# A change to a kernel

A Trainium2 kernel in raw Bass. Each change is traced through the code before it is run; then its result is given, and at the end why.

## The inputs

The reference program's inputs, by name, type and shape:

~~~text
x: float32 [1250, 512]
src: int32 [20000]
dst: int32 [20000]
edge_attr_4: float32 [20000, 4]
edge_attr_8: float32 [20000, 8]
L0_gnn_Wq: float32 [512, 512]
L0_gnn_Wk: float32 [512, 512]
L0_gnn_Wv: float32 [512, 512]
L0_gnn_Wo: float32 [512, 512]
L0_gnn_ln1_g: float32 [512]
L0_gnn_ln1_b: float32 [512]
L0_gnn_ln2_g: float32 [512]
L0_gnn_ln2_b: float32 [512]
L0_gnn_W1: float32 [512, 256]
L0_gnn_b1: float32 [256]
L0_gnn_W2: float32 [256, 512]
L0_gnn_b2: float32 [512]
L0_ffn_gate_w: float32 [8, 512]
L0_ffn_gate_b: float32 [8]
L0_ffn_w1: float32 [8, 512, 2048]
L0_ffn_b1: float32 [8, 2048]
L0_ffn_w2: float32 [8, 2048, 512]
L0_ffn_b2: float32 [8, 512]
L1_gnn_W_up0: float32 [128, 128]
L1_gnn_W_up1: float32 [128, 128]
L1_gnn_W_mlp1: float32 [8, 64]
L1_gnn_W_mlp2: float32 [64, 64]
L1_gnn_W_mlp3: float32 [64, 64]
L1_gnn_W_mlp4: float32 [64, 512]
L1_gnn_W_out0: float32 [256, 128]
L1_gnn_W_out1: float32 [256, 128]
L1_ffn_Wr_sp: float32 [512, 8]
L1_ffn_br_sp: float32 [8]
L1_ffn_Wr_fq: float32 [512, 8]
L1_ffn_br_fq: float32 [8]
L1_ffn_Ws1: float32 [512, 256]
L1_ffn_bs1: float32 [256]
L1_ffn_Ws2: float32 [256, 512]
L1_ffn_bs2: float32 [512]
L1_ffn_W1_sp: float32 [8, 512, 256]
L1_ffn_b1_sp: float32 [8, 256]
L1_ffn_W2_sp: float32 [8, 256, 512]
L1_ffn_b2_sp: float32 [8, 512]
L1_ffn_W1_fq: float32 [8, 512, 256]
L1_ffn_b1_fq: float32 [8, 256]
L1_ffn_W2_fq: float32 [8, 256, 512]
L1_ffn_b2_fq: float32 [8, 512]
~~~

## The kernel

This version passes the check below. Parts that the changes do not touch are left out, as marked.

~~~python
import math
from contextlib import ExitStack
import concourse.bass as bass
from concourse import mybir
F32 = mybir.dt.float32
F16 = mybir.dt.float16
F32R = mybir.dt.float32r
I32 = mybir.dt.int32
U32 = mybir.dt.uint32
ALU = mybir.AluOpType
ACT = mybir.ActivationFunctionType
X_AXIS = mybir.AxisListType.X
NODES, DIM, EDGES = 1250, 512, 20000
P = 125
TILES = NODES // P
KC = DIM // 128
HEADS, DK = 8, 64
EARLY = 6
RAW_TILES, RAW_HEADS, RESIDENT = 9, 5, 4
RAWS = RAW_HEADS * (RAW_TILES - 1) + RESIDENT
LANES, EPP = 128, 1
HALFB, BLOCKS, REGIONS, REGION, CRING = 64, 2 * TILES, 4, 1024, 12
EMAIN = EDGES // LANES
ETAIL = EDGES - EMAIN * LANES
ECOLS = EMAIN + 1
FILLS = 4
BATCH = 16
GROUP = LANES * EPP
GROUPS = (EDGES + BLOCKS * GROUP) // GROUP
GROUPS += GROUPS % 2
ETILES = GROUPS * EPP
SLOTS = ETILES * LANES
assert GROUPS % 4 == 0 and CRING % 4 == 0
# ... lines 34 to 39 stand in the diff
CAP0 = int(1.2 * NODES / EXPERTS)
ROWS0 = CAP0 + 1
# ... lines 42 to 60 left out
def gnn_moe_gnn_moe(nc, I, out):
# ... lines 62 to 66 left out
    def tile_in(stack, side="left"):
        return lambda name, shape, dt=F32: stack.enter_context(nc.sbuf_tensor(fresh(name), shape, dt, side=side))
    def bank_in(stack):
        return lambda name, shape, dt=F32: stack.enter_context(nc.psum_tensor(fresh(name), shape, dt))
    finished = []
    def sems_in(stack):
        def allocate(*names):
            handles = [nc.alloc_semaphore(name=fresh(n)) for n in names]
            stack.callback(finished.extend, handles)
            return handles
        return allocate
# ... lines 78 to 85 left out
    rec_dram = dram("rec_dram", (SLOTS, REC))
# ... lines 87 to 95 left out
    with top:
        sb = tile_in(top)
        X = sb("X", [P, TILES, DIM])
        FT = sb("FT", [128, KC, NODES])
        ident = sb("ident", [128, 128])
        ones = sb("ones", [128, 128])
        before = sb("before", [128, 128])
# ... lines 103 to 105 left out
        in_x = [X[:].rearrange("p t d -> p (t d)")[:, SLOT * u:SLOT * u + NODES] for u in range(4)]
        count = sb("count", [128, 128])
# ... lines 108 to 116 stand in the diff
                routed, hots_ready, totals, recs_ready, pos_ready = sems_in(st)(
                    "routed", "one_hots_ready", "totals_ready", "recs_ready", "positions_ready")
                scattered = sems_in(st)("recs_scattered0", "recs_scattered1")
                stats_done, root_done, applied, turned, turned_moved = sems_in(st)(
                    "ln_stats", "ln_root", "ln_applied", "x_turned", "turned_moved")
                done, moved, upper_moved, v_moved = sems_in(st)(
                    "product_done", "product_moved", "upper_moved", "values_moved")
                (v_done,) = sems_in(st)("values_done")
# ... lines 125 to 127 left out
                raw_moved = sems_in(st)("raw_moved_by_act", "raw_moved_by_dve")
# ... lines 129 to 137 left out
                EDGE_PARTS = [(0, 8), (8, 48), (48, ECOLS)]
                base, grp = sb("base", [LANES, BLOCKS]), sb("grp", [LANES, BLOCKS])
# ... lines 140 to 143 left out
                def flat_part(tile, part):
                    c0, c1 = EDGE_PARTS[part]
                    return tile[:, BLOCKS * c0:BLOCKS * c1]
                def part_of(tile, part):
                    c0, c1 = EDGE_PARTS[part]
                    return flat_part(tile, part).rearrange("p (b c) -> p b c", c=c1 - c0)
# ... lines 150 to 152 left out
                fill = sb("fill", [LANES, ETILES // FILLS, REC])
                stats, mv = sb("stats", [P, TILES, 6]), sb("mv", [P, TILES, 2])
                root, rstd = sb("root", [P, TILES]), sb("rstd", [P, TILES])
                HT, QT = FT, sb("QT", [128, 2, NODES])
# ... lines 157 to 163 stand in the diff
                      .rearrange("p (h c) -> p h c", h=RAW_HEADS) for u in range(3)]
                PACED = 2 * BATCH
# ... lines 166 to 169 left out
                def raw_head(m):
                    return ((0, 2, 3, 4, 6) if m < RAWS - RESIDENT else (0, 2, 4, 6))[m % RAW_HEADS]
# ... lines 172 to 178 left out
                with nc.Block() as block:
                    @block.sync
                    def _(sp):
# ... lines 182 to 208 left out
                        def fetch_queries(k):
# ... lines 210 to 212 left out
                            for half in range(2):
                                mine = slice(DK * half, DK * (half + 1))
                                sp.dma_start(QF[k % 3][mine, 0:4], q_dram[:, 0:HEADS:2, P * tile:P * (tile + 1)]).then_inc(q_back[k % 3], 16)
# ... lines 216 to 218 left out
                        for m in range(RAWS - RESIDENT):
                            if m in (7, 12, 17):
                                fetch_queries(6 + (m - 7) // 5)
                            sp.wait_ge(raw_moved[m % 2], m // 2 + 1)
                            for p0, p1 in TILE_PARTS:
                                sp.dma_start(raw_dram[m, p0:p1, :], in_x[m % 4][p0:p1]).then_inc(raw_stored[m % 4], 16)
# ... lines 225 to 230 stand in the diff
                        nc.gpsimd.memset(dstI[:, EMAIN:], -1)
                        nc.gpsimd.memset(a4[:, EMAIN, :], 0.0)
# ... lines 233 to 239 left out
                        nc.gpsimd.iota(numbers[:], pattern=[[1, GROUPS]], base=0, channel_multiplier=0,
                                       allow_small_or_imprecise_dtypes=True)
                        nc.gpsimd.iota(count[:], pattern=[[1, 128]], base=0, channel_multiplier=0,
                                       allow_small_or_imprecise_dtypes=True)
                        nc.gpsimd.memset(zeros[:], 0.0).then_inc(consts, 1)
                        pool.wait_ge(consts, 1)
                        nc.gpsimd.affine_select(out=before[:], in_=before[:], compare_op=ALU.is_ge, fill=1.0,
                                                base=0, pattern=[[-1, 128]], channel_multiplier=1)
                        nc.gpsimd.affine_select(out=ident[:], in_=ident[:], compare_op=ALU.not_equal, fill=1.0,
                                                base=0, pattern=[[-1, 128]], channel_multiplier=1)
                        nc.gpsimd.affine_select(out=earlier[:], in_=earlier[:], compare_op=ALU.is_ge, fill=1.0,
                                                base=0, pattern=[[1, 128]], channel_multiplier=-1).then_inc(consts, 1)
# ... lines 252 to 259 left out
                        for c in range(ECOLS):
                            for part, (c0, c1) in enumerate(EDGE_PARTS):
# ... lines 262 to 264 left out
                            batch = c // BATCH
                            jobs_due = len(jobs) * (c - PACED) // (ECOLS - PACED)
                            if c > PACED and jobs_due > len(jobs) * (c - 1 - PACED) // (ECOLS - PACED):
                                pool.wait_ge(done, jobs_due)
                            if c % BATCH == 0 and batch >= 2:
                                pool.wait_ge(scattered[batch % 2], 16 * BATCH * (batch // 2))
# ... lines 271 to 276 stand in the diff
                    @block.vector
                    def _(dve):
# ... lines 279 to 287 left out
                        for b in range(BLOCKS):
                            last = nc.vector.tensor_scalar(ge[:, b, :], dst16[:], float(P * (b // 2) + HALFB * (b % 2)), None, ALU.is_ge)
# ... lines 290 to 361 left out
                        for m in range(KC * len(CHUNKS)):
# ... lines 363 to 365 left out
                            for half in range(2):
                                mine, others = slice(DK * half, DK * (half + 1)), slice(DK * (1 - half), DK * (2 - half))
                                last = nc.vector.tensor_tensor(KT[others, 2 * j + half, c0:c0 + cn], ps[mine, n % 8, 0:cn],
                                                               KT[mine, 2 * j + half, c0:c0 + cn].bitcast(F32), ALU.subtract)
# ... lines 370 to 377 left out
                        for m in range(1, RAWS, 2):
                            dve.wait_ge(raw_scored, m + 1)
                            if m >= 4:
                                dve.wait_ge(raw_stored[m % 4], 32 * (m // 4))
# ... lines 382 to 387 stand in the diff
                        pe.wait_ge(halves_ready, 1)
                        pe.wait_ge(hots_ready, len(EDGE_PARTS))
                        chunks = [(part, c, min(WIDE, c1 - c0 - c)) for part, (c0, c1) in enumerate(EDGE_PARTS) for c in range(0, c1 - c0, WIDE)]
                        chunks.sort(key=lambda chunk: -chunk[2])
                        for which, sums in enumerate((ones16, before16)):
                            for i, (part, c, cn) in enumerate(chunks):
                                last = nc.tensor.matmul(ps[:, TOTALS[which], 0:BLOCKS * WIDE].rearrange("p (b c) -> p b c", c=WIDE)[:, :, 0:cn],
# ... lines 395 to 415 left out
                        def project_values(t):
# ... lines 417 to 419 left out
                            last.then_inc(v_done, 1)
# ... lines 421 to 425 left out
                        pe.wait_ge(v_moved, AHEAD_V)
                        for m in range(RAWS):
                            k = m // RAW_HEADS
                            pe.wait_ge(q_split, k + 1)
                            if m >= 2:
                                pe.wait_ge(raw_moved[m % 2], m // 2)
# ... lines 432 to 437 left out
                            if m % 4 == 3 and t < TILES:
                                if t >= AHEAD_V + 2:
                                    pe.wait_ge(v_moved, t - 1)
                                project_values(t)
                    @block.scalar
                    def _(act):
# ... lines 444 to 465 left out
                        def move_values(t):
                            act.wait_ge(v_done, t + 1)
                            nc.scalar.activation(V[:, t, :], ps[:P, value_bank(t), :], ACT.Copy).then_inc(v_moved, 1)
# ... lines 469 to 480 left out
                        for m in range(0, RAWS, 2):
# ... lines 482 to 484 left out
                            nc.scalar.activation(in_x[m % 4], raw_ps[0][:, 0:NODES], ACT.Copy).then_inc(raw_moved[0], 1)
# ... lines 486 to 489 left out
        def layer_norm(src, dst, gain=None, shift=None, add_to=None, turned_to=None, chunks=None, pool_work=None):
            with ExitStack() as st:
                sb = tile_in(st)
                stats_done, root_done, steps, params, applied = sems_in(st)(
# ... lines 494 to 542 left out
        def turning(stack, src, dst, chunks, ready=None):
            chunks = chunks or [lambda t, k=k: src[:, t, 128 * k:128 * (k + 1)] for k in range(KC)]
            ps = bank_in(stack)("ps", [128, 4, 512])
# ... lines 546 to 563 left out
        def query_tiles(stack):
# ... lines 565 to 569 left out
            def stage(sp, i):
# ... lines 571 to 575 left out
            def split(pool, i, par):
# ... lines 577 to 587 left out
        def dense_params(stack, space):
            sems = sems_in(stack)("wo_in", "w1_in", "w2_in", "ln1_in", "ln2_in", "b2_in", "small_in")
            wo_in, w1_in, w2_in, ln1_in, ln2_in, b2_in, small_in = sems
            flat = space[:].rearrange("p t n -> p (t n)")
# ... lines 592 to 600 left out
            def load(sp):
# ... lines 602 to 608 left out
                sp.dma_start(b2, row(I["L0_gnn_b2"]).broadcast_to([P, DIM])).then_inc(b2_in, 16)
                sp.dma_start(W2, I["L0_gnn_W2"].rearrange("(k p) n -> p k n", p=128)).then_inc(w2_in, 16)
# ... lines 611 to 639 stand in the diff
                            body(AHEAD * r + k, k)
                    for g in range(SETS // AHEAD * AHEAD, SETS):
                        body(g, g % AHEAD)
# ... lines 643 to 660 stand in the diff
                            pool.sem_inc(granted, 1)
                        groups(pool, grant)
                        split(pool, 0, 0)
# ... lines 664 to 672 stand in the diff
                            step(nc.vector.tensor_copy(srcI[:, mine], RECS[:, mine, 0]))
                            nc.vector.tensor_scalar(parityI[:, mine], srcI[:, mine], 1, None, ALU.bitwise_and)
                            step(nc.vector.tensor_scalar(srcI[:, mine], srcI[:, mine], 1, None, ALU.arith_shift_right))
                            nc.vector.tensor_copy(RECS[:, mine, 0], srcI[:, mine])
                            step(nc.vector.scalar_tensor_tensor(out=key16[:, groups_of, :].rearrange("p g t -> p (g t)"),
                                                                in0=parityI[:, mine], scalar=float(HALFB), in1=RECS[:, mine, 1],
                                                                op0=ALU.mult, op1=ALU.add))
                        keys(0)
                        dve.wait_ge(numbered, 1)
                        def one_hots(g, k):
# ... lines 683 to 702 stand in the diff
                                spotI[0:1, SET * g:SET * (g + 1)], [mybir.EngineType.PE], min_val=0, max_val=(REGIONS - 1) * REGION,
                                skip_runtime_bounds_check_because="the table holds a block number masked to the regions, times their size")
                            pe.wait_ge(hot, g + 1)
                            for t in range(SET):
                                slot = (SET * g + t) % CRING
                                for c0, cn in PARTS:
                                    last = nc.tensor.matmul(ps[:, bass.ds(spots[t] + c0, cn)], ohD[:, g % AHEAD, :, t],
                                                            ohS[:, slot, c0:c0 + cn], start=False, stop=False, skip_group_check=True)
# ... lines 711 to 717 stand in the diff
                            rows = HALFB if half == 0 else P - HALFB
                            first = REGION * (b % REGIONS)
                            if b < BLOCKS - 1:
                                end = act.value_load(endI[0:1, b:b + 1], min_val=CRING, max_val=ETILES + CRING)
                                act.wait_ge(counted, end)
                            else:
                                act.wait_ge(counted, ETILES + CRING)
                            for odd in range(2):
                                nc.scalar.activation(masks(i)[HALFB * half:HALFB * half + rows, odd:NODES:2],
                                                     ps[HALFB * odd:HALFB * odd + rows, first:first + HALFN], ACT.Ln,
                                                     bias=least[HALFB * odd:HALFB * odd + rows, :], scale=4.0).then_inc(logged, 1)
                            if b + REGIONS < BLOCKS:
                                act.wait_ge(logged, 2 * (b + 1))
                                nc.scalar.activation(ps[:, first:first + HALFN], zeros[:, 0:1].to_broadcast([128, HALFN]),
                                                     ACT.Copy).then_inc(evicted, 1)
        def attend(KT, V, masks, T, QS, tiles_scored, q_split, stage, split, load_params):
            with ExitStack() as st:
                sb, pb = tile_in(st), bank_in(st)
# ... lines 736 to 738 left out
                spread, lifted, deepened = sems_in(st)("inverse_spread", "values_lifted", "mask_deepened")
                zeroed, x_back = sems_in(st)("rows_zeroed", "x_back")
                raw_in = sems_in(st)(*[f"raw_in{u}" for u in range(4)])
                S = sb("S", [P, 2, NODES])
# ... lines 743 to 768 left out
                with nc.Block() as block:
                    @block.sync
                    def _(sp):
# ... lines 772 to 782 left out
                        sp.wait_ge(masked, HEADS * EARLY)
# ... lines 784 to 796 left out
                    def _(pe):
# ... lines 798 to 831 left out
                        def step(r, par, h, earlier, after):
                            i = 2 * r + par
                            n = HEADS * i + h
                            if after >= 2 and n + 2 in scored_at:
                                pe.wait_ge(masked, older[n + 2] + 1)
                                scores(n + 2)
                            if earlier >= 2:
                                if h % 2 == 0:
                                    pe.wait_ge(copied, 2 * n)
                                if h == 2:
                                    pe.wait_ge(normed, i + 1)
                                values(par if h >= 2 else 1 - par, (h // 2 - 1) % PAIRS, h % 2)
                                if h == 1:
                                    spread_inverse(1 - par, i)
                            if after >= 1:
                                pe.wait_ge(copied, 2 * (n + 1))
                                pe.wait_ge(probs_ready, n + 2)
                                turn(n + 1)
# ... lines 850 to 855 left out
                        pe.wait_ge(copied, 2 * HEADS * TILES)
# ... lines 857 to 860 left out
                    def _(dve):
                        def deepen(i):
# ... lines 863 to 870 stand in the diff
                                dve.wait_ge(raw_in[raw_number[n] % 4], 32 * (raw_number[n] // 4))
                            nc.vector.tensor_tensor_reduce(
                                out=place_of[n], in0=score_ps[:P, 0:NODES] if n in scored_at else place_of[n],
                                in1=masks(2 * pairs - 2 + par),
# ... lines 875 to 891 left out
                        def step(r, par, h, earlier, after):
                            i = 2 * r + par
                            n = HEADS * i + h
                            if after >= 2:
                                if second_older.get(n + 2) is not None:
                                    dve.wait_ge(turned, 2 * (second_older[n + 2] + 1))
                                ahead = (HEADS * par + h + 2) // HEADS
                                mask(n + 2, ahead % 2, (h + 2) % HEADS, r + 1 + ahead // 2)
                            if h == 1 and earlier >= 2:
                                normalise(i - 1, 1 - par)
                            if after >= 1:
                                if earlier >= 3:
                                    dve.wait_ge(valued, pairs_before(r, par, h))
                                copy(n + 1, h + 1)
                            if h == 3 and i + 1 < TILES:
                                deepen(i + 1)
                            if h == HEADS - 1:
                                dve.wait_ge(probs_ready, n + 1)
                                nc.vector.reciprocal(rz[:], z[:, par, :]).then_inc(inverse, 1)
                                nc.vector.tensor_scalar(has[:], mx[:, par, h:h + 1], 1e20, None, ALU.is_lt).then_inc(inverse, 1)
# ... lines 912 to 918 stand in the diff
                        for r in range(TILES // 2):
                            two_tiles(r, step, r == 0, r == TILES // 2 - 1)
# ... lines 921 to 937 left out
                        def step(r, par, h, earlier, after):
                            n = 2 * HEADS * r + HEADS * par + h
                            if h == 1 and earlier >= 2:
                                lift(2 * r + par - 1, 1 - par)
                            if after >= 2:
                                ahead = (HEADS * par + h + 2) // HEADS
                                exp(n + 2, ahead % 2, (h + 2) % HEADS)
                            if after >= 1:
                                if earlier >= 3:
                                    act.wait_ge(valued, pairs_before(r, par, h))
                                copy(n + 1, h + 1)
# ... lines 949 to 954 left out
        def dense(N, probs, best, bestI, params, edge_work, sync_work, pool_work):
# ... lines 956 to 958 left out
            with ExitStack() as st:
                sb, pb = tile_in(st), bank_in(st)
# ... lines 961 to 966 left out
                mixed, stats1, root1, steps, normed1 = sems_in(st)("mixed", "stats1", "root1", "steps", "normed1")
# ... lines 968 to 1234 left out
        def edge_inputs(stack):
            sb = tile_in(stack)
            RECS = sb("RECS_mlp", [128, ETILES, REC])
            W1b, W2b, W3b = sb("W1b", [128, 4, 128]), sb("W2b", [128, 128]), sb("W3b", [128, 128])
            blank, loaded = sems_in(stack)("mlp_blank", "mlp_loaded")
# ... lines 1240 to 1247 left out
            def load(sp):
                sp.dma_start(RECS[:], rec_dram.rearrange("(p c) w -> p c w", p=128)).then_inc(loaded, 16)
                sp.wait_ge(blank, 1)
                for tile in range(8):
                    half = tile % 2
                    sp.dma_start(W1b[REC * tile + 8:REC * (tile + 1), tile // 2, EHID * half:EHID * (half + 1)], I["L1_gnn_W_mlp1"]).then_inc(loaded, 16)
                for half in range(2):
                    mine = slice(EHID * half, EHID * (half + 1))
                    sp.dma_start(W2b[mine, mine], I["L1_gnn_W_mlp2"]).then_inc(loaded, 16)
                    sp.dma_start(W3b[mine, mine], I["L1_gnn_W_mlp3"]).then_inc(loaded, 16)
            def turn_first(pe, x, bank):
                pe.wait_ge(loaded, 16 * 13)
# ... lines 1260 to 1274 left out
        def edge_layers(stack, inputs, banks):
            RECS, W, done, out, fT, h1 = inputs
# ... lines 1277 to 1281 left out
            def where(step):
                r, rest = divmod(step, 8)
                stage, x = divmod(rest, 2)
# ... lines 1285 to 1287 left out
            def on_pe(pe, step):
                r, stage, x, batch, cols = where(step)
                if batch >= ECHUNKS:
                    return
                pe.wait_ge(out[x], 4 * r + stage)
# ... lines 1293 to 1305 left out
            def on_act(act, step):
                r, stage, x, batch, cols = where(step)
                if batch >= ECHUNKS:
                    return
                act.wait_ge(done[x], 4 * r + stage + 1)
                if stage == 0:
                    used = REC * cols // 64
                    nc.scalar.activation(fT[0:used, x, :], banks[x][0:used, 0:128], ACT.Copy).then_inc(out[x], 1)
                else:
# ... lines 1315 to 1317 left out
                    nc.scalar.activation(dst, banks[x][:, 0:cols], ACT.Silu, scale=scales[stage - 1]).then_inc(out[x], 1)
# ... lines 1319 to 1326 left out
        def place_choices(N, best, bestI, weight, slot_in, slot_out, sync_work, load_rows, edges):
            with ExitStack() as st:
                sb, pb = tile_in(st), bank_in(st)
                steps, numbered, w8_ready, turned, first_out, second_out, compared, ranked = sems_in(st)(
# ... lines 1331 to 1345 left out
                base, node, nodeF = (sb("base", [P, TILES, 2]), sb("node", [P, TILES, 2], I32),
                                     sb("nodeF", [P, TILES, 2]))
                place, kept = sb("place", [P, TILES, 2]), sb("kept", [P, TILES, 2])
                ps = pb("ps", [128, 2, 2048])
# ... lines 1350 to 1354 left out
                with nc.Block() as block:
# ... lines 1356 to 1364 left out
                    def _(pool):
# ... lines 1366 to 1370 left out
                        nc.gpsimd.iota(node[:], pattern=[[P, TILES], [NODES, 2]], base=EXPERTS * ROWS0,
                                       channel_multiplier=1).then_inc(numbered, 1)
# ... lines 1373 to 1389 left out
                    def _(dve):
# ... lines 1391 to 1408 left out
                        dve.wait_ge(numbered, 1)
# ... lines 1410 to 1535 left out
        def experts0(first, hidden_stored):
            with ExitStack() as st:
                sb, pb = tile_in(st), bank_in(st)
# ... lines 1539 to 1553 left out
                flat = FT[:].rearrange("p k n -> p (k n)")
# ... lines 1555 to 1701 left out
        def send_rows(stack, picks, turn_ps, up_ps):
# ... lines 1703 to 1708 left out
            W = sb("Wup", [128, 2, MUL])
# ... lines 1710 to 1811 left out
        def messages(MSG, picks):
            BATCH = 8
# ... lines 1814 to 1817 left out
            with ExitStack() as st:
                sb, pb = tile_in(st), bank_in(st)
                RECS = sb("RECS", [128, ETILES, REC])
                (recs_loaded,) = sems_in(st)("recs_loaded")
                (listed,) = sems_in(st)("blocks_listed")
                arrived = sems_in(st)(*[f"rows_arrived{t}" for t in range(BATCH)])
# ... lines 1824 to 1851 left out
                with nc.Block() as block:
                    @block.sync
                    def _(sp):
                        load_mix(sp)
                        first_added(sp)
                        sp.dma_start(RECS[:], rec_dram.rearrange("(p c) w -> p c w", p=128)).then_inc(recs_loaded, 16)
                        for half in range(2):
                            sp.dma_start(W4[EHID * half:EHID * (half + 1), :], I["L1_gnn_W_mlp4"]).then_inc(w_loaded, 16)
                        for c in range(ECHUNKS):
                            if c == 2:
                                store_rows(sp)
                            if c >= 2:
                                sp.wait_ge(weighed, BATCH // 2 * (c - 1))
# ... lines 1865 to 1867 left out
                    def _(pool):
                        nc.gpsimd.iota(lane[:], pattern=[[1, HALFB]], base=0, channel_multiplier=0,
                                       allow_small_or_imprecise_dtypes=True).then_inc(numbered, 1)
                        pool.sem_inc(products, BATCH)
# ... lines 1872 to 1874 left out
                        def gather(g, par, tiles):
                            nc.gpsimd.tensor_copy(idx[:, par, 0:tiles], srcI[:, bass.ds(BATCH * g, tiles)]).then_inc(idx_ready, 1)
                            pool.wait_ge(idx_ready, g + 2)
                            pool.sem_inc(tick, 1)
                            for t in range(tiles):
                                pool.wait_ge(products, BATCH * g + t + 1)
# ... lines 1881 to 1887 left out
                    def _(pe):
                        def weigh(g, par, pair):
                            if pair == 0:
                                pe.wait_ge(h3_in[par], 16 * (g // 2 + 1) if isinstance(g, int) else 8 * g + 16 - 8 * par)
                            pe.wait_ge(products, BATCH * g + 2 * pair + BATCH - 2)
# ... lines 1893 to 1917 left out
                        def work(g, par, tiles):
                            for t in range(tiles):
# ... lines 1920 to 1926 left out
                                pe.wait_ge(products, n + 1 + BATCH)
                                pe.wait_ge(weighted, n + 1 + BATCH)
# ... lines 1929 to 1932 left out
                    def _(act):
                        def work(g, par, tiles):
                            act.wait_ge(one_hots, g + 1)
                            act.sem_inc(tick, 1)
                            for t in range(tiles):
                                act.wait_ge(summed, BATCH * g + t + 1 + BATCH - OHY)
# ... lines 1939 to 1944 left out
                        nc.scalar.activation(MSG[:, CLEARED_BY_DVE + 4:, :], zeros[:].unsqueeze(1).to_broadcast(rest), ACT.Copy
                                             ).then_inc(cleared, 1)
                        mix_on_act(act)
                        act.wait_ge(recs_loaded, 16)
                        rounds(act, work)
                    @block.vector
                    def _(dve):
                        def take_sums(g1, bank):
                            block = dve.value_load(blocks_of[0:1, bass.ds(g1, 1)], min_val=0, max_val=BLOCKS - 1)
                            dve.wait_ge(summed, g1 + BATCH - LAG + 1)
# ... lines 1955 to 1966 left out
                        def between(t):
                            if t < 2:
                                first = CLEARED_BY_DVE + 2 * t
                                nc.vector.memset(MSG[:, first:first + 2, :], 0.0).then_inc(cleared, 1)
                            elif t == LATE:
                                dve.wait_ge(recs_loaded, 16)
                                nc.vector.tensor_copy(srcI[:], RECS[:, :, 0]).then_inc(idx_ready, 1)
# ... lines 1974 to 1983 left out
                            elif t == LATE + 2:
                                dve.wait_ge(numbered, 1)
# ... lines 1986 to 1988 left out
                        dve.wait_ge(cleared, 3)
                        dve.wait_ge(listed, 1)
                        dve.sem_inc(summed, BATCH)
                        dve.sem_inc(weighted, BATCH)
                        dve.sem_inc(taken, 1)
                        def work(g, par, tiles):
                            for t in range(tiles):
                                n = BATCH * g + t
                                dve.wait_ge(summed, n + BATCH + 1 - SUMS)
                                dve.wait_ge(weighed, BATCH // 2 * g + t // 2 + 1)
# ... lines 1999 to 2007 left out
                                if t == 0 and next_size(g):
                                    dve.wait_ge(weighted, BATCH * g + BATCH)
# ... lines 2010 to 2014 left out
        def tail(MSG, N, top_of, slots, expertI, load_bank, load_biases):
# ... lines 2016 to 2018 left out
            with ExitStack() as st:
                sb, pb = tile_in(st), bank_in(st)
                wout_in, wg_in, ws1_in, ws2_in, bs2_in = sems_in(st)("wout_in", "wg_in", "ws1_in", "ws2_in", "bs2_in")
                bias_turned, bias_ready = sems_in(st)("bias_turned", "bias_ready")
                turned_m, moved_m, mixed, added, stats_done, root_done, steps, scaled = sems_in(st)(
# ... lines 2024 to 2030 left out
                W = sb("Wout", [128, 4, MUL])
# ... lines 2032 to 2048 left out
                pairs = [(((1, 0), (0, 3)), 0)] + [(((0, i), (1, 1 + i)), 2) for i in range(3)]
                jobs = [(m, c0, cn) for c0, cn in CHUNKS for m in range(2)]
                PLACE = 2
                with nc.Block() as block:
# ... lines 2053 to 2068 left out
                    def _(pool):
# ... lines 2070 to 2074 left out
                        nc.gpsimd.iota(rev[:], pattern=[[-1, EXPERTS]], base=EXPERTS, channel_multiplier=0,
                                       allow_small_or_imprecise_dtypes=True).then_inc(reversed_ready, 1)
# ... lines 2077 to 2087 left out
                    def _(pe):
# ... lines 2089 to 2173 left out
                        flat = oh[:].rearrange("p n e -> p (n e)")
                        nc.tensor.matmul(turn_ps[:P, 0:TOTALS], before[:P, :P], flat, start=True, stop=True)
                        nc.tensor.matmul(gate_ps[:P, 0:TOTALS], ones[:P, :P], flat, start=True, stop=True).then_inc(totals, 1)
# ... lines 2177 to 2306 left out
        def bank_weights(stack, bank, up=None):
# ... lines 2308 to 2310 left out
            (loaded,) = sems_in(stack)("bank_loaded_" + bank)
            def load(sp, experts=(0, EXPERTS)):
                mine = slice(*experts)
                sp.dma_start(up[:, mine], I["L1_ffn_W1_" + bank][mine].rearrange("e (k p) n -> p e k n", p=128)
                             ).then_inc(loaded, 16)
                sp.dma_start(down[:, mine], I["L1_ffn_W2_" + bank][mine].rearrange("e (k p) n -> p e k n", p=128)
                             ).then_inc(loaded, 16)
# ... lines 2318 to 2338 left out
        def experts1(expertI, first, space, N_rows, slots_of_second, biases, picks, result):
# ... lines 2340 to 2343 left out
            with ExitStack() as st:
                sb, pb = tile_in(st), bank_in(st)
# ... lines 2346 to 2360 left out
                flat = FT[:].rearrange("p k n -> p (k n)")
# ... lines 2362 to 2368 left out
                with nc.Block() as block:
# ... lines 2370 to 2429 left out
                    def _(pe):
# ... lines 2431 to 2438 left out
                        def up(n):
                            W, _, loaded = resident[n // TT1]
                            if n % TT1 == 0:
                                pe.wait_ge(loaded, 32 if n == 0 else 32 * EXPERTS)
# ... lines 2443 to 2459 left out
                        def down(n):
                            W = resident[n // TT1][1]
# ... lines 2462 to 2531 left out
        first_params = ExitStack()
        with ExitStack() as attention:
            sb1 = tile_in(attention)
# ... lines 2535 to 2541 stand in the diff
            def masks(i):
# ... lines 2543 to 2549 stand in the diff
            best, bestI = sb1("best", [P, TILES, 8]), sb1("bestI", [P, TILES, 8], U32)
            weight = sb1("weight", [P, TILES, 2])
            slot_in, slot_out = sb1("slot_in", [P, TILES, 2], I32), sb1("slot_out", [128, TILES, 2], I32)
            with ExitStack() as first:
                weights_of_first, load_first_weights, load_first_rows = first_weights(first)
                with ExitStack() as routing:
                    sb2 = tile_in(routing)
# ... lines 2557 to 2559 left out
                    first_params.close()
# ... lines 2561 to 2597 left out
~~~

## The check

Each version is built for the chip and then run in the instruction-level simulator with its race detector on. The run must end, and the outputs must be finite and agree with the reference within bounds. A version can fail by a data race, a semaphore race, a deadlock, NaN or inf, wrong values, a read of memory that it has not written, or a refusal by the build. The simulator fills memory that was never written with NaN and refuses most reads of bytes that still belong to an earlier tile.

## Change 1, to the kernel above

~~~diff
--- before.py
+++ after.py
@@ -34,6 +34,9 @@
 EHID = 64
 ECHUNKS = -(-ETILES // 8)
 REC = 16
+EARLY_SETS = 12
+RECS_PARTS = ((0, 4 * EARLY_SETS), (4 * EARLY_SETS, ETILES))
+SET, WIDEN, KEYS = 4, 626, 2 * HALFB
 EPS = 1e-5
 CHUNKS = [(0, 512), (512, 512), (1024, NODES - 1024)]
 EXPERTS = 8
@@ -108,9 +111,9 @@
         tiny = sb("tiny", [128, 1])
         blockI = sb("blockI", [128, GROUPS + 1], I32)
         low = sb("low", [128, GROUPS])
-        def front(KT, V, turnI, spotI, endI):
+        def front(KT, V, turnI, spotI, endI, records, keys_by_tile, nodes16, loaded, numbered, ps):
             with ExitStack() as st:
-                sb, pb = tile_in(st), bank_in(st)
+                sb = tile_in(st)
                 dst_in, src_in, attr_in, x_in = sems_in(st)("dst_in", "src_in", "attr_in", "x_in")
                 w_in = sems_in(st)("wq_in", "wk_in", "wv_in")
                 consts, blanked, fill_ready, filled = sems_in(st)("consts_ready", "tails_blank", "fill_ready", "rec_filled")
@@ -157,7 +160,6 @@
                 with ExitStack() as projecting:
                     W = [tile_in(projecting)(f"Wqkv{i}", [128, KC, DIM]) for i in range(3)]
                 QS = [sb(f"QS{u}", [128, 2, RAW_HEADS, P], F32R) for u in range(3)]
-                ps = pb("ps", [128, 8, 512])
                 TOTALS = (6, 7)
                 raw_ps = [ps[:P, 3 * r:3 * r + 3, :].rearrange("p b n -> p (b n)") for r in range(2)]
                 QF = [QT[:].rearrange("p j n -> p (j n)")[:, RAW_HEADS * P * u:RAW_HEADS * P * (u + 1)]
@@ -225,6 +227,12 @@
                         sp.wait_ge(x_stored, 32)
                         for u in range(4):
                             sp.wait_ge(raw_stored[u], 32 * (RAWS // 4 - 1))
+                        sp.wait_ge(v_done, TILES)
+                        for b in range(2):
+                            sp.wait_ge(scattered[b], 16 * sum(1 for c in range(ECOLS) if c // BATCH % 2 == b))
+                        for part, (c0, c1) in enumerate(RECS_PARTS):
+                            sp.dma_start(records[:, c0:c1, :], rec_dram.rearrange("(p c) w -> p c w", p=128)[:, c0:c1, :]
+                                         ).then_inc(loaded[part], 16)
                     @block.gpsimd
                     def _(pool):
                         nc.gpsimd.memset(srcI[:, EMAIN:], 0)
@@ -271,6 +279,11 @@
                             pool.indirect_dma_start(
                                 out=rec_dram, out_offset=bass.IndirectOffsetOnAxis(ap=pos[0:rows_of, c:c + 1], axis=0),
                                 in_=recs[0:rows_of, c, :], in_offset=None).then_inc(scattered[batch % 2], 16)
+                        pool.wait_ge(v_done, TILES)
+                        nc.gpsimd.iota(keys_by_tile, pattern=[[1, KEYS], [0, SET]], base=0, channel_multiplier=0,
+                                       allow_small_or_imprecise_dtypes=True)
+                        nc.gpsimd.iota(nodes16, pattern=[[1, WIDEN]], base=0, channel_multiplier=0,
+                                       allow_small_or_imprecise_dtypes=True).then_inc(numbered, 1)
                         for b in range(2):
                             mine = sum(1 for c in range(ECOLS) if c // BATCH % 2 == b)
                             pool.wait_ge(scattered[b], 16 * mine)
@@ -382,6 +395,10 @@
                             nc.vector.tensor_copy(in_x[m % 4], raw_ps[1][:, 0:NODES]).then_inc(raw_moved[1], 1)
                             if m in (7, 11, 17, 21, 27, 31):
                                 split_lower(m // 5 + 2)
+                        for by in raw_moved:
+                            dve.wait_ge(by, RAWS // 2)
+                        dve.wait_ge(v_moved, TILES)
+                        nc.vector.memset(ps[:], 0.0)
                     @block.tensor
                     def _(pe):
                         pe.wait_ge(consts, 2)
@@ -611,29 +628,20 @@
                 sp.dma_start(g2, row(I["L0_gnn_ln2_g"]).broadcast_to([P, DIM])).then_inc(ln2_in, 16)
                 sp.dma_start(s2, row(I["L0_gnn_ln2_b"]).broadcast_to([P, DIM])).then_inc(ln2_in, 16)
             return sems, (Wo, W1, W2, g1, s1, g2, s2, b2, braw, Wraw, biasB), load
-        def count_edges(masks, stage, split, turnI, spotI, endI):
+        def count_edges(masks, stage, split, turnI, spotI, endI, RECS, keys_by_tile, nodes16, loaded, numbered, banks):
             HALFN = NODES // 2
-            WIDEN = 626
             PARTS = [(0, 512), (512, HALFN - 512)]
-            SET = 4
             AHEAD, SETS = CRING // SET, GROUPS // SET
-            EARLY_ROUNDS = 4
             with ExitStack() as st:
                 sb, pb = tile_in(st), bank_in(st)
-                RECS = sb("recs_in", [128, ETILES, REC])
-                PARTS_OF_RECS = ((0, SET * AHEAD * EARLY_ROUNDS), (SET * AHEAD * EARLY_ROUNDS, ETILES))
-                loaded = sems_in(st)("recs_loaded0", "recs_loaded1")
-                numbered, cleared, steps, hot, counted, logged, evicted = sems_in(st)(
-                    "nodes_numbered", "cleared", "steps", "one_hots_ready", "counted", "logged",
-                    "evicted")
+                steps, hot, counted, logged, evicted, least_set = sems_in(st)(
+                    "steps", "one_hots_ready", "counted", "logged", "evicted", "least_set")
                 (granted,) = sems_in(st)("region_granted")
-                nodes16 = sb("nodes16", [128, WIDEN], F16)
                 srcI, parityI = sb("srcI", [128, ETILES], I32), sb("parityI", [128, ETILES], I32)
                 key16 = sb("key16", [128, GROUPS, EPP], F16)
                 ohS, ohD = sb("ohS", [128, CRING, WIDEN], F16), sb("ohD", [128, CRING // SET, 2 * HALFB, SET], F16)
-                keys_by_tile = sb("keys_by_tile", [128, 2 * HALFB, SET], F16)
                 least = sb("least", [128, 1])
-                ps = pb("ps", [128, REGIONS * REGION])
+                ps = banks[:].rearrange("p b n -> p (b n)")
                 def groups(engine, body):
                     with engine.Fori(0, SETS // AHEAD) as r:
                         for k in range(AHEAD):
@@ -643,18 +651,11 @@
                 with nc.Block() as block:
                     @block.sync
                     def _(sp):
-                        for part, (c0, c1) in enumerate(PARTS_OF_RECS):
-                            sp.dma_start(RECS[:, c0:c1, :], rec_dram.rearrange("(p c) w -> p c w", p=128)[:, c0:c1, :]
-                                         ).then_inc(loaded[part], 16)
                         sp.wait_ge(loaded[1], 16)
                         stage(sp, 0)
                     @block.gpsimd
                     def _(pool):
-                        nc.gpsimd.memset(least[:], 2.0 ** -60)
-                        nc.gpsimd.iota(keys_by_tile[:], pattern=[[1, 2 * HALFB], [0, SET]], base=0, channel_multiplier=0,
-                                       allow_small_or_imprecise_dtypes=True)
-                        nc.gpsimd.iota(nodes16[:], pattern=[[1, WIDEN]], base=0, channel_multiplier=0,
-                                       allow_small_or_imprecise_dtypes=True).then_inc(numbered, 1)
+                        nc.gpsimd.memset(least[:], 2.0 ** -60).then_inc(least_set, 1)
                         def grant(g, k):
                             turn = pool.value_load(turnI[0:1, bass.ds(SET * g + SET, 1)], min_val=1, max_val=BLOCKS)
                             pool.wait_ge(evicted, turn)
@@ -664,9 +665,8 @@
                     @block.vector
                     def _(dve):
                         step = Chain(dve, steps)
-                        nc.vector.memset(ps[:], 0.0).then_inc(cleared, 1)
                         def keys(part):
-                            c0, c1 = PARTS_OF_RECS[part]
+                            c0, c1 = RECS_PARTS[part]
                             mine, groups_of = slice(c0, c1), slice(c0 // EPP, c1 // EPP)
                             dve.wait_ge(loaded[part], 16)
                             nc.vector.tensor_tensor(RECS[:, mine, 1], RECS[:, mine, 1], low[:, groups_of], ALU.subtract)
@@ -683,20 +683,22 @@
                             n = SET * g
                             dve.wait_ge(granted, g + 1)
                             dve.wait_ge(counted, n + SET)
-                            nc.vector.tensor_tensor(ohD[:, k], keys_by_tile[:],
+                            nc.vector.tensor_tensor(ohD[:, k], keys_by_tile,
                                                     key16[:, n:n + SET, :].rearrange("p a t -> p (a t)")
                                                     .unsqueeze(1).to_broadcast([128, 2 * HALFB, SET]), ALU.is_equal)
                             for t in range(SET):
-                                last = nc.vector.tensor_scalar(ohS[:, SET * k + t, :], nodes16[:], RECS[:, n + t, 0:1],
+                                last = nc.vector.tensor_scalar(ohS[:, SET * k + t, :], nodes16, RECS[:, n + t, 0:1],
                                                                None, ALU.is_equal)
                             last.then_inc(hot, 1)
                         for g in range(SETS):
-                            if g == AHEAD * EARLY_ROUNDS:
+                            if g == EARLY_SETS:
                                 keys(1)
                             one_hots(g, g % AHEAD)
+                        dve.wait_ge(logged, 4)
+                        step(nc.vector.scalar_tensor_tensor(out=masks(0), in0=masks(0), scalar=2.5e28, in1=masks(0),
+                                                            op0=ALU.mult, op1=ALU.min))
                     @block.tensor
                     def _(pe):
-                        pe.wait_ge(cleared, 1)
                         pe.sem_inc(counted, CRING)
                         for g in range(SETS):
                             _, spots = nc.values_load_multi_w_load_instructions(
@@ -711,7 +713,7 @@
                             last.then_inc(counted, SET)
                     @block.scalar
                     def _(act):
-                        act.wait_ge(numbered, 1)
+                        act.wait_ge(least_set, 1)
                         act.sem_inc(evicted, REGIONS)
                         for b in range(BLOCKS):
                             i, half = b // 2, b % 2
@@ -863,8 +865,8 @@
                             nc.vector.scalar_tensor_tensor(out=masks(i), in0=masks(i), scalar=2.5e28, in1=masks(i),
                                                            op0=ALU.mult, op1=ALU.min).then_inc(deepened, 1)
                         def mask(n, par, h, pairs):
-                            if h == 0:
-                                dve.wait_ge(deepened, 2 * pairs - 1 + par)
+                            if h == 0 and n:
+                                dve.wait_ge(deepened, n // HEADS)
                             if n in scored_at:
                                 dve.wait_ge(scored, scored_at[n])
                             elif raw_number[n] >= RESIDENT:
@@ -912,7 +914,6 @@
                                 dve.wait_ge(inverse, 3 * i + 2)
                                 nc.vector.tensor_scalar(rz_wide[:], rz[:].unsqueeze(2).to_broadcast([P, HEADS, DK]),
                                                         has[:], None, ALU.mult).then_inc(inverse, 1)
-                        deepen(0)
                         mask(0, 0, 0, 1)
                         mask(1, 0, 1, 1)
                         copy(0, 0)
@@ -2535,7 +2536,15 @@
             KT, V = sb1("KT", [128, HEADS, NODES], F32R), sb1("V", [P, TILES, DIM])
             turnI, spotI = sb1("turnI", [128, GROUPS + 1], I32), sb1("spotI", [128, GROUPS], I32)
             endI = sb1("endI", [128, BLOCKS], I32)
-            front(KT, V, turnI, spotI, endI)
+            flat = FT[:].rearrange("p k n -> p (k n)")
+            marks_at, nodes_at = ETILES * REC, ETILES * REC + KEYS * SET // 2
+            records = flat[:, 0:ETILES * REC].rearrange("p (t w) -> p t w", w=REC)
+            keys_by_tile = flat[:, marks_at:nodes_at].bitcast(F16).rearrange("p (k t) -> p k t", t=SET)
+            nodes16 = flat[:, nodes_at:nodes_at + WIDEN // 2].bitcast(F16)
+            recs_loaded, (numbered,) = sems_in(attention)("recs_loaded0", "recs_loaded1"), sems_in(attention)("nodes_numbered")
+            counting = ExitStack()
+            banks = bank_in(counting)("ps", [128, 8, 512])
+            front(KT, V, turnI, spotI, endI, records, keys_by_tile, nodes16, recs_loaded, numbered, banks)
             recycle()
             early_masks = tile_in(first_params, side="right")("early_masks", [128, EARLY, NODES])
             late_masks = sb1("late_masks", [P, TILES - EARLY, NODES])
@@ -2543,7 +2552,8 @@
                 return early_masks[:P, i, :] if i < EARLY else late_masks[:, i - EARLY, :]
             *params, load_params = dense_params(first_params, early_masks)
             QS, tiles_scored, q_split, stage, split = query_tiles(attention)
-            count_edges(masks, stage, split, turnI, spotI, endI)
+            count_edges(masks, stage, split, turnI, spotI, endI, records, keys_by_tile, nodes16, recs_loaded, numbered, banks)
+            counting.close()
             attend(KT, V, masks, FT, QS, tiles_scored, q_split, stage, split, load_params)
         with ExitStack() as moe:
             sb1 = tile_in(moe)
~~~

### Trace

1. The hunks, in order.
- Constants: `EARLY_SETS` = 12, `RECS_PARTS`, `SET`, `WIDEN`, `KEYS` = 128 become global.
- `front` takes `records`, `keys_by_tile`, `nodes16`, `loaded`, `numbered`, `ps`; `pb` goes.
- `ps = pb(...)` leaves `front`.
- SP in `front`: waits on `v_done` and `scattered`, then loads `records` from `rec_dram` on `loaded[0..1]`.
- Pool in `front`: waits on `v_done`, two iotas, increments `numbered`.
- DVE in `front`: waits on `raw_moved` and `v_moved`, then `memset(ps[:], 0.0)`.
- `count_edges`: its own `RECS`, `nodes16`, `keys_by_tile`, `ps`, `cleared` go; `least_set` is new.
- SP loads and iotas leave `count_edges`; the `least` memset increments `least_set`.
- DVE: PSUM memset removed, names changed, a deepen of `masks(0)` appended after `logged` reaches 4.
- PE loses the `cleared` wait; ACT waits on `least_set`.
- `attend`: new `deepened` threshold; `deepen(0)` removed.
- Caller: three views of `FT`, semaphores on `attention`, `banks` on `counting`.

2. Constants. EMAIN = 20000 // 128 = 156, ECOLS = 157. GROUPS = (20000 + 20·128) // 128 = 176, ETILES = 176, SETS = 44, AHEAD = 3. The old split point was SET·AHEAD·EARLY_ROUNDS = 48 and the new is 4·12 = 48; the trigger `g == 12` equals the old 3·4. Set 12 is the first to read column 48, so `keys(1)` still comes in time.

3. Views of `FT`. A row is 4·1250 = 5000 fp32. `records` takes 0 to 2816, `keys_by_tile` 2816 to 3072 (256 words, 512 halves = 128·4), `nodes16` 3072 to 3385 (313 words, 626 halves). All lie inside the row, are disjoint, and start on 4-byte boundaries. The three are SBUF, which DMA and GpSimd may both write.

4. Can SP or Pool overwrite `FT` while `front` still reads it? `HT, QT = FT, ...` makes `FT` the transposed input of the projections. Both writers begin with `wait_ge(v_done, TILES)`. In the `RAWS` loop, RAWS = 5·8 + 4 = 44, and `m % 4 == 3` gives up to 11 calls of `project_values(t)`, guarded by `t < TILES`. Each ends in `last.then_inc(v_done, 1)` on the matmul. The Trainium skill, "TensorE: Matmul & The Clock Gate", states that matmuls start and finish in program order, so value 10 covers the last value projection and every projection issued before it. The writes of `HT` precede those reads. Whether another engine reads `HT` lies in lines left out; among printed lines the wait closes it.

5. The load from `rec_dram`. SP waits for `scattered[b]` at 16 times the column count. Batches 0, 2, 4, 6, 8 hold 80 columns, giving 1280; batches 1, 3, 5, 7 hold 64 and batch 9 holds 13, so 77 columns give 1232. These are the full totals, the same that Pool awaits, so no mix of partial increments meets them early. SP watches intermediate values pass without a wait on them. The wait on `filled` is left out. Each part has its own `loaded` semaphore with one DMA.

6. Do `loaded` and `numbered` survive to `count_edges`? `recycle()` runs directly after `front`; its body is left out. `sems_in` does `stack.callback(finished.extend, handles)`, so handles join `finished` only when their stack closes. These three belong to `attention`, still open. The readers wait as before: `dve.wait_ge(loaded[part], 16)`, `dve.wait_ge(numbered, 1)`, `sp.wait_ge(loaded[1], 16)`. The loads may still be in flight when `front` ends; their source `rec_dram` and target `FT` both outlive it. `numbered` sits on the second iota only, as before; each GpSimd core writes its own partitions in order, so the first iota is done too.

7. The PSUM memset. It covers all 8 banks. DVE waits for `raw_moved[0]` and `raw_moved[1]` at RAWS // 2 = 22: ACT copies m = 0, 2, …, 42 (22 copies) and DVE m = 1, …, 43 (22 copies), so both are reached and include DVE's own last read. `v_moved` at 10 covers ACT's ten `move_values` copies and, through `v_done`, the value matmuls. The raw matmul of m = 43 is covered by `dve.wait_ge(raw_scored, 44)`, and all earlier matmuls by program order. ACT's earlier PSUM reads stand in lines left out and come before the projections feed the raw scores. No cycle arises, since nothing in `front` waits on the memset.

8. What orders that memset before the counting matmuls, now that `cleared` is gone? The memset is in `front`'s block, the matmuls in a later block. Independently, PE does `pe.wait_ge(hot, g + 1)`, and `hot` comes from DVE instructions behind several `step` waits on the same strict FIFO queue. The Trainium skill, "PSUM — Partial Sum Buffer", gives a zero memset with no `first_mm` as correct whatever the written-bits hold: add and overwrite agree on zero. Every matmul here has `start=False`. `banks` flattened is [128, 4096], the old shape. `counting.close()` precedes `attend`, and `recycle()` shows no PSUM use. ACT's `zeros` reads stay as they were.

9. `least`. ACT waits on `least_set`, incremented by the memset itself: a direct edge to the bias read.

10. The moved deepen. Each block b gives two `logged` increments; b = 0 and 1 write both halves of `masks(0)`, so 4 is exactly complete, on one in-order engine. It is appended after the loop, where `logged` has long passed 4: block 0 and 1 wait on `counted`, which depends on `hot`, all issued earlier. ACT meanwhile writes `masks(i)` for i ≥ 1, other bytes. The `step` wrapper waits for completion, and `attend` is a new block, so `mask(0, 0, 0, 1)` needs no `deepened` wait.

11. `deepened` in `attend`. `deepen(i + 1)` runs at h == 3 for i = 0 to 8, nine increments. `mask(n + 2, ...)` gets head 0 at h == 6. For n = 8 the wait is 1, met by `deepen(1)`; for n = 40 it is 5; for n = 72 it is 9. The old formula gave 2·pairs − 1 + par = tile + 1, one more, matching the removed call. Any other waits on `deepened` would stand in lines left out.

12. `FT` afterwards. `attend` uses it as `T` in a later block, when `records` and the iota tables are finished. `stage` and `split` bodies are left out; no printed line ties them to `FT`. SBUF use falls, since three tiles vanish.

13. Weighing. No printed line yields a fault. The riskiest new accesses are the writes into `FT` during `front`, closed by `wait_ge(v_done, TILES)` on both SP and Pool, and the all-bank memset, closed by the `raw_moved` and `v_moved` waits. Residual doubt concerns semaphores carried across `recycle()`, answered by their allocation on `attention`. The version is expected to pass.

Verdict before the run: it passes the check (chance of passing: 69 in 100).

### Result

The version passed the check. It also gave the right result on a Trainium2 chip.

## Why change 1 passed

A near version failed with a data race:

~~~text
RaceCondition: Single-core race (core 0)
WRITE(ps) without proper synchronization with prior op READ(ps) which is DVE instruction #179, but this WRITE is only synchronized with DVE instructions through #178.
Prior Instruction I-1127 : DVE TensorCopy wait:S[raw_stored3]>=320 out=[dt.float32@X_set+3840:[[5120, 125], [1, 1250]]] in=[dt.float32@ps_set+1536:[[4096, 125], [1, 1250]]]  update:S[raw_moved_by_dve]++1
Current Instruction I-1130 : DVE Memset wait:S[values_moved]>=10 out=[dt.float32@ps_set:[[4096, 128], [1, 4096]]] mode=Const constant=0 
~~~

From that version to this one (the hunks that bear on the fault; 6 others are left out):

~~~diff
--- before.py
+++ after.py
@@ -397,5 +396,6 @@
                             if m in (7, 11, 17, 21, 27, 31):
                                 split_lower(m // 5 + 2)
-                        dve.wait_ge(raw_moved[0], RAWS // 2)
+                        for by in raw_moved:
+                            dve.wait_ge(by, RAWS // 2)
                         dve.wait_ge(v_moved, TILES)
                         nc.vector.memset(ps[:], 0.0)
~~~

The most fragile place is the new `nc.vector.memset(ps[:], 0.0)` at the end of `front`'s DVE stream. It writes all 8 banks, and `raw_ps[1]` (banks 3 to 5, offset 1536) has just been read by DVE's copy for m = 43. The loop `for by in raw_moved: dve.wait_ge(by, RAWS // 2)` closes this. The odd m from 1 to 43 give 22 copies, each incrementing `raw_moved[1]`, so the value 22 means DVE's last read has finished.

The near version waited on `raw_moved[0]`, ACT's copies, and on `v_moved`, but not on `raw_moved[1]`. Its message names the pair. I-1127 is the DVE TensorCopy from `ps_set+1536`, waiting on `raw_stored3` at 320 = 32·(43 // 4), which is m = 43. I-1130 is the Memset, synchronized with DVE only through #178, while the copy is #179.

The deciding rule comes from the message: for a write such as this memset, the race detector does not accept queue order on DVE as ordering it after an earlier read of the same bytes; a wait that covers the read, or an explicit drain, is needed. The Trainium skill, "VectorE: DVE Perf Modes", measures stale data for a same-engine read after a write; it does not say what a write after a read does, so harm on the chip from the near version is not shown.

The writes into `FT` are held by `wait_ge(v_done, TILES)` on SP and Pool.

The trace in hindsight. Step 7 decided it: it counted 22 copies per engine and noted that the `raw_moved[1]` wait includes DVE's own last read, the edge the near version lacked. Steps 4, 5, 6, 7, 8, 10, 11 and 12 rested partly on left-out lines: other readers of `HT`, the `filled` wait, `recycle()`, ACT's earlier PSUM reads, the body of `Chain` behind `step`, any other waits on `deepened`, and `stage` and `split`. The pass settles the doubt about `recs_loaded` and `numbered` surviving `recycle()`, and shows that the `deepened` thresholds 1 to 9 are met.

To carry over. When a clearing write is moved to the end of an engine's stream, list every earlier reader of those bytes, the same engine's own reads included, and check that each read is covered by a wait at its full count or by an explicit drain.
